# Expert combine moved from vector adds to gate-diagonal matmuls in PSUM, gather semaphores split by tile group, attention start-up loads reordered

A Trainium2 kernel in raw Bass, reviewed for correctness before it was run.

## The reference

~~~python
import numpy as np
import jax
import jax.numpy as jnp
def _softmax(x, axis=-1):
    return jax.nn.softmax(x, axis=axis)
def _gelu(x):
    return jax.nn.gelu(x, approximate=True)
def _silu(x):
    return jax.nn.silu(x)
def _sigmoid(x):
    return jax.nn.sigmoid(x)
def _layernorm(x, axis=-1, eps=1e-05):
    m = jnp.mean(x, axis=axis, keepdims=True)
    v = jnp.var(x, axis=axis, keepdims=True)
    return (x - m) / jnp.sqrt(v + eps)
def _scatter_add(tgt, idx, src, axis=0):
    return tgt.at[idx].add(src)
def _segment_sum(src, seg, n):
    return jax.ops.segment_sum(src, seg, n)
kernel_name = 'mk_seq_postln_d1_jaxref_r8_1b7d3c'
def setup_inputs(seed: int=0):
    np.random.seed(seed)
    _w = jnp.asarray
    def _L0_attn_setup():
        import jax, jax.numpy as jnp
        import numpy as np
        H, P, N, DM = (32, 64, 64, 128)
        DI = H * P
        TH = H * (N // 2)
        DPROJ = 2 * DI + 2 * N + H + TH + H
        def _rms(x, w, eps=1e-05):
            return x * jax.lax.rsqrt(jnp.mean(x * x, -1, keepdims=True) + eps) * w
        key = jax.random.key(seed)
        ks = jax.random.split(key, 5)
        return {'u': jax.random.normal(ks[0], (2, 256, DM), jnp.float32), 'in_proj_w': jax.random.normal(ks[1], (DPROJ, DM), jnp.float32) * (1.0 / np.sqrt(DM)), 'dt_bias': jax.random.normal(ks[2], (H,), jnp.float32), 'A_log': jnp.log(jax.random.uniform(ks[3], (H,), jnp.float32, 1.0, 16.0)), 'D': jnp.ones((H,), jnp.float32), 'B_norm_w': jnp.ones((N,), jnp.float32), 'C_norm_w': jnp.ones((N,), jnp.float32), 'B_bias': jnp.ones((H, N), jnp.float32), 'C_bias': jnp.ones((H, N), jnp.float32), 'norm_w': jnp.ones((DI,), jnp.float32), 'out_proj_w': jax.random.normal(ks[4], (DM, DI), jnp.float32) * (1.0 / np.sqrt(DI))}
    _L0_attn_in = _L0_attn_setup()
    def _L0_ffn_setup():
        import jax, jax.numpy as jnp
        import numpy as np
        TOP_K = 2
        CAP_FACTOR = 1.25
        MIN_CAPACITY = 4
        key = jax.random.key(seed)
        k1, k2, k3, k4 = jax.random.split(key, 4)
        B, T, C, E = (8, 256, 128, 8)
        x = jax.random.normal(k1, (B, T, C), dtype=jnp.float32)
        w_g = jax.random.normal(k2, (E, C), dtype=jnp.float32) * 0.02
        c_fc = jax.random.normal(k3, (E, C, 4 * C), dtype=jnp.float32) * 0.02
        c_proj = jax.random.normal(k4, (E, 4 * C, C), dtype=jnp.float32) * 0.02
        return {'x': x, 'w_g': w_g, 'c_fc': c_fc, 'c_proj': c_proj}
    _L0_ffn_in = _L0_ffn_setup()
    _d = {'L0_attn_u': _L0_attn_in['u'], 'L0_attn_in_proj_w': _L0_attn_in['in_proj_w'], 'L0_attn_dt_bias': _L0_attn_in['dt_bias'], 'L0_attn_A_log': _L0_attn_in['A_log'], 'L0_attn_D': _L0_attn_in['D'], 'L0_attn_B_norm_w': _L0_attn_in['B_norm_w'], 'L0_attn_C_norm_w': _L0_attn_in['C_norm_w'], 'L0_attn_B_bias': _L0_attn_in['B_bias'], 'L0_attn_C_bias': _L0_attn_in['C_bias'], 'L0_attn_norm_w': _L0_attn_in['norm_w'], 'L0_attn_out_proj_w': _L0_attn_in['out_proj_w'], 'L0_ffn_w_g': _L0_ffn_in['w_g'], 'L0_ffn_c_fc': _L0_ffn_in['c_fc'], 'L0_ffn_c_proj': _L0_ffn_in['c_proj']}
    _x0 = _d['L0_attn_u']
    _d['L0_attn_u'] = jax.random.normal(jax.random.fold_in(jax.random.key(seed), 1), (8, 256, 128), dtype=_x0.dtype)
    del _x0
    return _d
def reference(L0_attn_u, L0_attn_in_proj_w, L0_attn_dt_bias, L0_attn_A_log, L0_attn_D, L0_attn_B_norm_w, L0_attn_C_norm_w, L0_attn_B_bias, L0_attn_C_bias, L0_attn_norm_w, L0_attn_out_proj_w, L0_ffn_w_g, L0_ffn_c_fc, L0_ffn_c_proj):
    def _L0_attn_ref(u, in_proj_w, dt_bias, A_log, D, B_norm_w, C_norm_w, B_bias, C_bias, norm_w, out_proj_w):
        import jax, jax.numpy as jnp
        import numpy as np
        H, P, N, DM = (32, 64, 64, 128)
        DI = H * P
        TH = H * (N // 2)
        DPROJ = 2 * DI + 2 * N + H + TH + H
        def _rms(x, w, eps=1e-05):
            return x * jax.lax.rsqrt(jnp.mean(x * x, -1, keepdims=True) + eps) * w
        Bsz, L, _ = u.shape
        proj = u @ in_proj_w.T
        z = proj[..., :DI]
        xin = proj[..., DI:2 * DI]
        Braw = proj[..., 2 * DI:2 * DI + N]
        Craw = proj[..., 2 * DI + N:2 * DI + 2 * N]
        off = 2 * DI + 2 * N
        dt_raw = proj[..., off:off + H]
        theta = proj[..., off + H:off + H + TH].reshape(Bsz, L, H, N // 2)
        lam = jax.nn.sigmoid(proj[..., off + H + TH:])
        dt = jax.nn.softplus(dt_raw + dt_bias)
        A = -jnp.exp(A_log)
        Bm = _rms(Braw, B_norm_w)[:, :, None, :] + B_bias
        Cm = _rms(Craw, C_norm_w)[:, :, None, :] + C_bias
        tc = jnp.cumsum(theta, axis=1)
        cos_t, sin_t = (jnp.cos(tc), jnp.sin(tc))
        def rope(v):
            v1, v2 = (v[..., :N // 2], v[..., N // 2:])
            return jnp.concatenate([v1 * cos_t - v2 * sin_t, v1 * sin_t + v2 * cos_t], -1)
        Bm, Cm = (rope(Bm), rope(Cm))
        xh = xin.reshape(Bsz, L, H, P)
        alpha = jnp.exp(dt * A)
        gamma = lam * dt
        beta = (1.0 - lam) * dt * alpha
        tofirst = lambda a: jnp.moveaxis(a, 1, 0)
        xs = (tofirst(xh), tofirst(Bm), tofirst(Cm), tofirst(alpha), tofirst(gamma), tofirst(beta))
        h0 = jnp.zeros((Bsz, H, P, N), jnp.float32)
        def step(carry, inp):
            h, prevBx = carry
            x_t, B_t, C_t, a_t, g_t, b_t = inp
            Bx = jnp.einsum('bhp,bhn->bhpn', x_t, B_t)
            h = a_t[..., None, None] * h + g_t[..., None, None] * Bx + b_t[..., None, None] * prevBx
            y = jnp.einsum('bhpn,bhn->bhp', h, C_t)
            return ((h, Bx), y)
        _, ys = jax.lax.scan(step, (h0, h0), xs)
        y = jnp.moveaxis(ys, 0, 1)
        y = y + xh * D[None, None, :, None]
        y = y.reshape(Bsz, L, DI)
        y = y * jax.nn.silu(z)
        y = _rms(y, norm_w)
        return y @ out_proj_w.T
    def _L0_ffn_ref(x, w_g, c_fc, c_proj):
        import jax, jax.numpy as jnp
        import numpy as np
        TOP_K = 2
        CAP_FACTOR = 1.25
        MIN_CAPACITY = 4
        B, T, C = x.shape
        E = w_g.shape[0]
        N = B * T
        capacity = max(MIN_CAPACITY, int(CAP_FACTOR * N * TOP_K / E))
        xf = x.reshape(N, C)
        logits = xf @ w_g.T
        top_logits, top_idx = jax.lax.top_k(logits, TOP_K)
        router_probs = jax.nn.softmax(top_logits, axis=-1)
        oh = jax.nn.one_hot(top_idx, E, dtype=jnp.int32)
        oh_t = oh.transpose(1, 0, 2).reshape(TOP_K * N, E)
        pos = jnp.cumsum(oh_t, axis=0).reshape(TOP_K, N, E).transpose(1, 0, 2)
        rank = jnp.sum((pos - 1) * oh, axis=-1)
        valid = rank < capacity
        probs_masked = router_probs * valid.astype(router_probs.dtype)
        rank_c = jnp.clip(rank, 0, capacity - 1)
        contrib = xf[:, None, :] * valid[..., None].astype(xf.dtype)
        buf = jnp.zeros((E, capacity, C), dtype=xf.dtype).at[top_idx, rank_c].add(contrib)
        h = jnp.einsum('ecd,edf->ecf', buf, c_fc)
        h = jnp.square(jax.nn.relu(h))
        expert_out = jnp.einsum('ecf,efd->ecd', h, c_proj)
        gathered = expert_out[top_idx, rank_c]
        out = jnp.sum(gathered * probs_masked[..., None], axis=1)
        return out.reshape(B, T, C)
    x = L0_attn_u
    x = _layernorm(x + _L0_attn_ref(x, L0_attn_in_proj_w, L0_attn_dt_bias, L0_attn_A_log, L0_attn_D, L0_attn_B_norm_w, L0_attn_C_norm_w, L0_attn_B_bias, L0_attn_C_bias, L0_attn_norm_w, L0_attn_out_proj_w), axis=-1)
    x = _layernorm(x + _L0_ffn_ref(x, L0_ffn_w_g, L0_ffn_c_fc, L0_ffn_c_proj), axis=-1)
    return x
_drawn_inputs = setup_inputs
def setup_inputs(seed=0):
    import zlib
    import numpy as np
    out = dict(_drawn_inputs(seed))
    spreads = {'L0_attn_D': (1.0, 0.6),
     'L0_attn_B_norm_w': (1.0, 0.6),
     'L0_attn_C_norm_w': (1.0, 0.6),
     'L0_attn_B_bias': (1.0, 0.6),
     'L0_attn_C_bias': (1.0, 0.6),
     'L0_attn_norm_w': (1.0, 0.2)}
    factors = {'L0_ffn_w_g': 3.229, 'L0_ffn_c_fc': 3.105, 'L0_ffn_c_proj': 2.85}
    for name, (base, spread) in spreads.items():
        noise = np.random.default_rng([zlib.crc32(name.encode()), seed]).standard_normal(out[name].shape)
        drawn = base * np.exp(spread * noise) if base else spread * noise
        out[name] = jnp.asarray(drawn.astype(out[name].dtype))
    for name, factor in factors.items():
        out[name] = (out[name] * factor).astype(out[name].dtype)
    return out
~~~

## The kernel before

This version passed the check below.

Parts that the change does not touch are left out, as marked.

~~~python
from contextlib import ExitStack
import concourse.bass as bass
import numpy as np
from concourse import mybir
F32 = mybir.dt.float32
BF16 = mybir.dt.bfloat16
U32 = mybir.dt.uint32
ALU = mybir.AluOpType
ACT = mybir.ActivationFunctionType
AX = mybir.AxisListType
BATCH, L, DM = 8, 256, 128
H, P, N = 32, 64, 64
DI = H * P
NH = N // 2
TOK = BATCH * L
TP = 128
NT = TOK // TP
TB = L // TP
EXP, TOPK, FF = 8, 2, 4 * DM
CAP = max(4, int(1.25 * TOK * TOPK / EXP))
EPS = 1e-5
HALVES = 2
HU = H // HALVES
HQ = 128 // NH
PU = HU // 2
UNITS = BATCH * HALVES
DU = HU * P
W_S = L + TP
CR = 3 * HU
CN = 64
ROUND = float(1.5 * 2 ** 23)
TWO_PI = float(np.nextafter(np.float32(2 * np.pi), np.float32(0)))
HALF_PI = float(np.float32(np.pi / 2))
NEG = -1e30
def sbuf(nc, stack, name, shape, dt=F32):
    return stack.enter_context(nc.sbuf_tensor(name, shape, dt))
def semaphores(nc, stack, names):
    return {n: stack.enter_context(nc.semaphore(n)) for n in names.split()}
def setup_phase(nc, ins, keep, dram):
    CHUNKS = 4
    TC = TOK // CHUNKS
    st = ExitStack()
    with st:
# ... lines 44 to 78 left out
        ps = [st.enter_context(nc.psum_tensor(f"su_ps{i}", [128, 512], F32)) for i in range(6)]
        pb = [st.enter_context(nc.psum_tensor(f"su_pb{i}", [128, 1024], BF16)) for i in range(2)]
# ... lines 81 to 86 left out
        RW = 2 * N + 4 * H
# ... lines 88 to 125 left out
        def _(pool):
# ... lines 127 to 131 left out
            P_ = nc.gpsimd
# ... lines 133 to 162 left out
        def _(pe):
# ... lines 164 to 201 left out
            for i in range(8):
                if i >= 2:
                    pe.wait_ge(s["su_ct_dve" if i % 2 else "su_ct_act"], 2 * (i // 2))
                for q in range(4):
                    last = nc.tensor.transpose(pb[i % 2][:, q * 128:(q + 1) * 128], cs[:, 2 * i + q % 2, q // 2, :], keep["ident_b"][:])
                last.then_inc(s["su_ct_ps"], 1)
        def decay_rows(eng, copy, i, ready):
            eng.wait_ge(s["su_ct_ps"], i + 1)
# ... lines 210 to 213 left out
        def _(act):
            A = nc.scalar
            def ones_of_heads(i):
                A.activation(keep["rh"][i][64:128], keep["hot"][64:128].unsqueeze(2).to_broadcast([64, HU, L]), ACT.Copy).then_inc(s["su_ones"], 1)
            act.wait_ge(s["su_hot"], 16)
            ones_of_heads(0)
            for p in range(0, NT // 2, 2):
                act.wait_ge(s["su_raw_ps"], p + 1)
                A.activation(raw[:, 2 * p:2 * p + 2, :].rearrange("p a c -> p (a c)"), ps[p % 4][:], ACT.Copy).then_inc(s["su_raw_act"], 1)
            act.wait_ge(s["su_raw_act"], 4)
            act.wait_ge(s["su_raw_dve"], 4)
            A.activation(sq[:].rearrange("p t k n -> p t (k n)"), raw[:, :, BC], ACT.Square).then_inc(s["su_sq"], 1)
            A.activation(sg[:, :, 0, :], raw[:, :, LAM], ACT.Sigmoid).then_inc(s["su_sg"], 1)
            A.activation(sg[:, :, 1, :], raw[:, :, LAM1], ACT.Sigmoid, scale=-1.0).then_inc(s["su_sg"], 1)
            act.wait_ge(s["su_x2"], 2)
            A.activation(ab2[:], x2[:], ACT.Abs).then_inc(s["su_abs"], 1)
            act.wait_ge(s["su_abs"], 1)
            act.wait_ge(s["su_small"], 16 * 8)
            A.activation(expa[:], alog[:], ACT.Exp).then_inc(s["su_expa"], 1)
            A.activation(ab2[:], ab2[:], ACT.Exp, scale=-1.0).then_inc(s["su_ex"], 1)
            act.wait_ge(s["su_ex"], 1)
            A.activation(ab2[:], ab2[:], ACT.Ln, bias=1.0).then_inc(s["su_ln"], 1)
            act.wait_ge(s["su_ms"], 1)
            A.activation(rs[:], nt[:], ACT.Sqrt).then_inc(s["su_rs"], 1)
            act.wait_ge(s["su_scan"], BATCH)
            A.activation(cum[:], cum[:], ACT.Copy, scale=float(1 / (2 * np.pi))).then_inc(s["su_cum"], 1)
            ones_of_heads(1)
            for q in range(4):
                t = slice(q * 512, (q + 1) * 512)
                act.wait_ge(s["su_v_ps"], q + 1)
                A.activation(vT[:, t], ps[q][:], ACT.Copy).then_inc(s["su_vT"], 1)
                A.activation(vN[:, t], ps[q][:], ACT.Copy, scale=-1.0).then_inc(s["su_vN"], 1)
            for i in range(0, 8, 2):
                decay_rows(act, lambda o, i_: A.activation(o, i_, ACT.Copy), i, s["su_ct_act"])
        @blk.vector
        def _(dve):
# ... lines 250 to 254 left out
            V = nc.vector
# ... lines 256 to 272 left out
            link(V.tensor_scalar(ms[:], ss[:], 1.0 / N, EPS, ALU.mult, ALU.add))
            V.reciprocal(nt[:], ms[:]).then_inc(s["su_ms"], 1)
            dve.wait_ge(s["su_ln"], 1)
            dve.wait_ge(s["su_x2"], 2)
# ... lines 277 to 287 left out
            for i in range(NT):
                for k in range(2):
                    V.scalar_tensor_tensor(nb[:, i, k, :], raw[:, i, k * N:(k + 1) * N], rs[:, i, k:k + 1], nw[:, k, :], ALU.mult, ALU.mult).then_inc(s["su_nb"], 1)
            dve.wait_ge(s["su_cA_ps"], 1)
            dve.wait_ge(s["su_set"], 4)
# ... lines 293 to 299 left out
            for k in range(3):
# ... lines 301 to 309 left out
                for a in range(2):
# ... lines 311 to 313 left out
                    else:
                        chain[0] += 1
                        n.then_inc(s["su_dve"], 1)
            V.tensor_scalar(cs[:, :, :, CN:CN + CR], cs[:, :, :, 0:CR], -1.0, None, ALU.mult).then_inc(s["su_cs"], 1)
            dve.wait_ge(s["su_cb"], 1)
            link(V.tensor_reduce(bcd[:], cb[:], AX.X, ALU.add))
# ... lines 320 to 328 left out
            link(V.tensor_tensor(own[:], own[:], gam[:], ALU.mult))
            decay_rows(dve, V.tensor_copy, 5, s["su_ct_dve"])
            link(V.tensor_tensor(own[:], own[:], dsk[:].unsqueeze(1).to_broadcast(tokens), ALU.add))
            decay_rows(dve, V.tensor_copy, 7, s["su_ct_dve"])
def attention_phase(nc, ins, keep, dram):
    AHEAD = 7
    RING = AHEAD + 1
    FIRST = 4
    TURNED = 4
    EARLY = 10
    ROTATED = 3
    ANGLES = HU - 3
    EXPS = [[] for _ in range(HU)]
    for i in range(HU):
        EXPS[FIRST + i * (HU - FIRST) // HU].append(AHEAD + i)
    ROTATE = [[] for _ in range(HU)]
    for i in range(HU):
        ROTATE[TURNED + i * (HU - TURNED) // HU].append(divmod(i, 2))
    TURN = {2 * j + 5: j for j in range(PU - 2)}
    st = ExitStack()
    with st:
# ... lines 350 to 357 left out
        G = sbuf(nc, st, "at_G", [128, 2, W_S])
# ... lines 359 to 364 left out
        pp, pc, pe_ = ([st.enter_context(nc.psum_tensor(f"at_{n}{i}", [128, 512], F32)) for i in range(2)] for n in ("pp", "pc", "pe"))
        py = st.enter_context(nc.psum_tensor("at_py", [128, 512], F32))
        pt = st.enter_context(nc.psum_tensor("at_pt", [128, 512], F32))
# ... lines 368 to 381 left out
        def _(sp):
            def load_sums(b):
                sp.dma_start(cb_[:], dram["cum"][:, bass.ds(b * L, L)]).then_inc(s["cum_in"], 16)
            def load_u(b):
                sp.dma_start(ub[:], ins["uT"][:, bass.ds(b * L, L)]).then_inc(s["u_in"], 16)
            def load_rows(b):
                for d in range(2):
                    sp.dma_start(v[d * N:(d + 1) * N], dram["v"][:, :, bass.ds(b * L, L)].rearrange("k r t -> r k t")).then_inc(s["v_in"], 16)
            def load_decays(par, b, heads, arrived):
                for h in heads:
                    sp.dma_start(rh[par][h:CR:HU, h, :], dram["cT"][par, h:CR:HU, bass.ds(b * L, L)]).then_inc(s[arrived], 16)
            def duplicate(a, g):
                sp.wait_ge(s["sc_ok"], 4 * a + 2 * g + 2)
                for c in range(2):
# ... lines 396 to 408 left out
                    sp.wait_ge(s["th_ps"], 2 * (n + 2))
                    load_sums(bn + 1)
                    sp.wait_ge(s["z_ps"], 4 * (n + 2))
                    load_u(bn + 1)
                    sp.wait_ge(s["rope_ok"], PU * (n + 2))
                    load_rows(bn + 1)
            load_rows(0)
            load_decays(0, 0, range(EARLY), "rh_early")
            duplicate(0, 0)
            load_decays(0, 0, range(EARLY, HU), "rh_late")
            duplicate(0, 1)
            slots(sp, slot)
        @blk.tensor
        def _(pe):
            def angles(a, par, b, g):
                if g == 0 and not first(b):
                    pe.wait_ge(s["cum_in"], 16 * b)
                if not first(a):
                    pe.wait_ge(s["zc_ok"], 4 * a + g - 1)
                for k in range(2):
                    j = par * HU // HQ + 2 * g + k
                    last = nc.tensor.matmul(pp[g][:, k * L:(k + 1) * L], w_theta[:, j * 128:(j + 1) * 128], cb_[:],
                                            start=True, stop=True)
                last.then_inc(s["th_ps"], 1)
            def project(a, par, b, q, w_, ready, done, before):
                tt, c = divmod(q, 2)
                if q < 2:
                    pe.wait_ge(s[before], 2 * a + q + 1 if before == "r_ok" else 4 * a + q + 3)
                else:
                    pe.wait_ge(s[done], 4 * a + q - 1)
# ... lines 439 to 442 left out
            def decay(n, par, b, h):
                if first(n):
                    if h in (0, EARLY):
                        pe.wait_ge(s["rh_late" if h else "rh_early"], 16 * (HU - EARLY if h else EARLY))
                elif h == 0:
                    pe.wait_ge(s[f"rh_in{par}"], 16 * HU * (b + par))
# ... lines 449 to 453 left out
                nc.tensor.matmul(e[:, L:W_S], LS[:, par, bass.ds(b * L + TP, TP)], rh[par][:, h, TP:L], start=True, stop=False)
                nc.tensor.matmul(e[:, L:W_S], identb[:], mask[:], start=False, stop=True).then_inc(s["e_ps"], 1)
            def scores(n, h):
                j, k = divmod(h, 2)
# ... lines 458 to 464 left out
            def output(n, par, h):
# ... lines 466 to 475 left out
                nc.tensor.matmul(y[:, 1], g[:, TP:L], xw[:, par, 0, c], start=True, stop=False)
                nc.tensor.matmul(y[:, 1], g[:, L:W_S], xw[:, par, 1, c], start=False, stop=True).then_inc(s["y_ps"], 1)
            def turn(n, j):
                pe.wait_ge(s["y2_ok"], PU * n + j + 1)
# ... lines 480 to 483 left out
                for tt in range(TB):
                    last = nc.tensor.transpose(pt[:, tt * TP:(tt + 1) * TP], yz[:, tt, j * 128:(j + 1) * 128], ident[:])
                last.then_inc(s["t_ps"], 1)
            def project_out(n, par):
                pe.wait_ge(s["t_ok"], PU * n + PU)
                for k in range(PU):
                    last = nc.tensor.matmul(pt[:, 0:L], w_out[:, par * PU + k, :], yT[:, k, :], start=(k == 0), stop=(k == PU - 1))
                last.then_inc(s["o_ps"], 1)
            def slot(n, par, bn, ba, bc):
                a, pa = n + 1, 1 - par
# ... lines 494 to 535 left out
        def _(act):
            def angles(a, g):
# ... lines 538 to 542 left out
                act.wait_ge(s["abs_ok"], 2 * a + g + 1)
                nc.scalar.activation(sine, sine, ACT.Sin, scale=-TWO_PI).then_inc(s["sc_ok"], 1)
                nc.scalar.activation(cosine, cosine, ACT.Sin, scale=-TWO_PI, bias=keep["half_pi"][:, 0:1]).then_inc(s["sc_ok"], 1)
            def keep_x(a, pa, q):
                tt, c = divmod(q, 2)
                act.wait_ge(s["x_ps"], 4 * a + q + 1)
                if q == 0 and not first(a) and not (isinstance(a, int) and a == 1):
                    act.wait_ge(s["y1_ok"], PU * (a - 1))
                nc.scalar.activation(xo[:, pa, tt, c * 512:(c + 1) * 512], pp[q % 2][:], ACT.Copy).then_inc(s["xs_ok"], 1)
            def keep_z(a, pa, q):
                tt, c = divmod(q, 2)
# ... lines 554 to 660 left out
        def _(dve):
            V = nc.vector
# ... lines 663 to 671 left out
            def rotate(a, pa, b, j, which):
                J = pa * PU + j
# ... lines 674 to 682 left out
                if which:
                    last.then_inc(s["rope_ok"], 1)
            def rotate_first(j):
                rotate(0, 0, 0, j, 0)
# ... lines 687 to 689 left out
            def weigh(n, h):
# ... lines 691 to 694 left out
                V.tensor_tensor(G[:, h % 2], pc[h % 2][:, 0:W_S], ex[:, h % RING], ALU.mult).then_inc(s["g_ok"], 1)
            def gate(n, par, j, parts=(0, 1)):
                if 0 in parts:
                    add_own(n, par, j)
# ... lines 699 to 754 left out
def moe_phase(nc, ins, keep, dram, out):
    KF = FF // 128
    CT = CAP // 128
    G = [(0, (CT + 1) // 2), ((CT + 1) // 2, CT)]
    WG = (G[0][1] - G[0][0]) * 128
    QT = 4
    NQ = EXP * CT
    NK = TOPK * NT
    assert CAP % 128 == 0 and WG <= 512 and TOPK * TOK == 4096
    st = ExitStack()
    with st:
# ... lines 766 to 807 left out
        fetch = sbuf(nc, st, "mo_fetch", [128, NQ], U32)
        send = sbuf(nc, st, "mo_send", [128, NQ], U32)
        gate = sbuf(nc, st, "mo_gate", [128, 2, NT])
        xs = sbuf(nc, st, "mo_xs", [128, 2, CT, DM])
        xsT = sbuf(nc, st, "mo_xsT", [128, 2, WG])
        hr = sbuf(nc, st, "mo_hr", [128, 2, WG])
        hh = sbuf(nc, st, "mo_hh", [128, 2, KF, WG])
        ys = sbuf(nc, st, "mo_ys", [128, 2, CT, DM])
        gy = sbuf(nc, st, "mo_gy", [128, NT, 2, DM])
        pu = [st.enter_context(nc.psum_tensor(f"mo_pu{i}", [128, 512], F32)) for i in range(4)]
        pd = [st.enter_context(nc.psum_tensor(f"mo_pd{i}", [128, 4, DM], F32)) for i in range(2)]
        px = [st.enter_context(nc.psum_tensor(f"mo_px{i}", [128, 512], F32)) for i in range(2)]
        s = semaphores(nc, st, "m_at_ps m_in m_zero m_zeroed m_dve m_rr m_rr_sq m_ms m_rs m_stat m_x1 m_xt_ps m_xt m_lg_ps m_oh m_rk_ps m_e m_e2 "
                               "m_pr m_isp m_ist m_idt m_tb_ps m_fetch m_send m_x1_out w_in0 w_in1 xs_in0 xs_in1 tr_ps xt_ok up_ps relu_ok h_ok "
                               "dn_ps ys_ok y_out0 y_out1 m_var m_std m_norm m_out m_store m_gy0 m_gy1 m_gy2 m_gy3 m_u0 m_u1 m_u2 m_u3")
        blk = st.enter_context(nc.Block())
        x1d, back = dram["x1"], dram["back"]
        @blk.sync
        def _(sp):
            for q in range(NT // QT):
                sp.dma_start(u[:, QT * q:QT * (q + 1), :], ins["u"].rearrange("(t p) c -> p t c", p=128)[:, QT * q:QT * (q + 1), :]).then_inc(s[f"m_u{q}"], 16)
            for dst, src in ((wg[:], ins["w_g"][:, :]), (low[:], ins["low"][:, :]), (places[:], ins["places"]), (tiles[:], ins["tiles"]),
                             (ids[:], ins["ids"]), (pref[:], ins["pref"].partition_broadcast(128)), (base[:], ins["base"].partition_broadcast(128))):
                sp.dma_start(dst, src).then_inc(s["m_in"], 16)
# ... lines 832 to 834 left out
            def load_weights(e, k):
                sp.dma_start(w1[:, k], ins["c_fc"][bass.ds(e, 1)].rearrange("o c f -> (o c) f")).then_inc(s[f"w_in{k}"], 16)
                sp.dma_start(w2[:, k], ins["c_proj"][bass.ds(e, 1)].rearrange("o (k p) c -> p (o k) c", p=128)).then_inc(s[f"w_in{k}"], 16)
            load_weights(0, 0)
            load_weights(1, 1)
            for q in range(NT // QT):
                sp.wait_ge(s["m_x1"], QT * (q + 1))
                sp.dma_start(x1d[q * QT * 128:(q + 1) * QT * 128, :].rearrange("(t p) c -> p t c", p=128), xr[:, QT * q:QT * (q + 1), :]).then_inc(s["m_x1_out"], 16)
            with sp.Fori(0, EXP // 2 - 1) as h:
                for k in range(2):
                    e = 2 * h + k
                    sp.wait_ge(s["dn_ps"], 2 * e + 2)
                    load_weights(e + 2, k)
            sp.wait_ge(s["m_x1_out"], 16 * (NT // QT))
            sp.wait_ge(s["y_out0"], 16 * CT * EXP // 2)
            sp.wait_ge(s["y_out1"], 16 * CT * EXP // 2)
            for q in range(NT // QT):
                for k in range(TOPK):
                    r = (k * NT + QT * q) * 128
                    sp.dma_start(gy[:, QT * q:QT * (q + 1), k, :], back[r:r + QT * 128, :].rearrange("(t p) c -> p t c", p=128)).then_inc(s[f"m_gy{q}"], 16)
            for q in range(NT // QT):
                sp.wait_ge(s["m_out"], QT * (q + 1))
                sp.dma_start(out.rearrange("(t p) c -> p t c", p=128)[:, QT * q:QT * (q + 1), :], xc[:, QT * q:QT * (q + 1), :]).then_inc(s["m_store"], 16)
            sp.wait_ge(s["m_store"], 16 * (NT // QT))
        @blk.gpsimd
        def _(pool):
            nc.gpsimd.memset(zero[:], 0.0).then_inc(s["m_zero"], 1)
            nc.gpsimd.memset(oneb[:], 1.0).then_inc(s["m_e"], 1)
            nc.gpsimd.memset(notf[:], 1.0).then_inc(s["m_e"], 1)
            pool.wait_ge(s["m_e"], 2)
            nc.gpsimd.memset(notf[:, :, 0:1], 0.0).then_inc(s["m_e"], 1)
            pool.wait_ge(s["m_ist"], 1)
            pool.wait_ge(s["m_in"], 16 * 7)
            nc.gpsimd.tensor_tensor(idt[:, :, 1, :], ist[:], ids[:, 1].unsqueeze(2).to_broadcast([128, NK, NQ]), ALU.mult).then_inc(s["m_idt"], 1)
            def gather(e):
                for t in range(CT):
                    i = e * CT + t
                    nc.gpsimd.indirect_dma_start(xs[:, e % 2, t, :], None, x1d[:, :], bass.IndirectOffsetOnAxis(ap=fetch[:, i:i + 1], axis=0),
                                                 bounds_check=TOK - 1, oob_is_err=False).then_inc(s[f"xs_in{e % 2}"], 16)
            def scatter(e):
                for g in range(2):
                    pool.wait_ge(s["ys_ok"], 2 * e + g + 1)
                    for t in range(*G[g]):
                        i = e * CT + t
                        nc.gpsimd.indirect_dma_start(back[:, :], bass.IndirectOffsetOnAxis(ap=send[:, i:i + 1], axis=0), ys[:, e % 2, t, :], None,
                                                     bounds_check=TOPK * TOK - 1, oob_is_err=False).then_inc(s[f"y_out{e % 2}"], 16)
            pool.wait_ge(s["m_fetch"], 1)
            pool.wait_ge(s["m_x1_out"], 16 * (NT // QT))
            gather(0)
            gather(1)
            pool.wait_ge(s["m_send"], 1)
            pool.wait_ge(s["m_zeroed"], 16 * (NK // 4))
            for e in range(EXP):
                if e + 2 < EXP:
                    pool.wait_ge(s["tr_ps"], 2 * e + 2)
                    gather(e + 2)
                scatter(e)
        @blk.tensor
        def _(pe):
            def router(q):
# ... lines 895 to 898 left out
                if q == 3:
                    last.then_inc(s["m_lg_ps"], 1)
            for i in range(NT):
                last = nc.tensor.transpose(pu[i // 4][:, (i % 4) * 128:(i % 4 + 1) * 128], keep["att"][:, i * 128:(i + 1) * 128],
                                           keep["ident"][:])
                if i % 4 == 3:
                    last.then_inc(s["m_at_ps"], 1)
            for q in range(4):
                pe.wait_ge(s["m_x1"], 4 * q + 4)
                for i in range(4 * q, 4 * q + 4):
                    last = nc.tensor.transpose(pu[q][:, (i % 4) * 128:(i % 4 + 1) * 128], xr[:, i, :], keep["ident"][:])
                last.then_inc(s["m_xt_ps"], 1)
                if q:
                    router(q - 1)
# ... lines 913 to 916 left out
            nc.tensor.matmul(px[1][:, 256:512], oneb[:], ohb[:].rearrange("p k e t -> p (k e t)"), start=True, stop=True).then_inc(s["m_rk_ps"], 1)
            pe.wait_ge(s["m_idt"], 2)
            for i in range(NK):
                pe.wait_ge(s["m_isp"], i + 1)
                last = nc.tensor.matmul(px[0][:, 0:2 * NQ], isp[:, i, :], idt[:, i].rearrange("p a q -> p (a q)"), start=(i == 0), stop=(i == NK - 1))
            last.then_inc(s["m_tb_ps"], 1)
            pe.wait_ge(s["m_send"], 1)
            def turn(e, k, g, start):
                i = 2 * e + g
                if g == 0:
                    pe.wait_ge(s[f"xs_in{k}"], 16 * CT if start else 8 * CT * (e - k) + 16 * CT)
                if not start:
                    pe.wait_ge(s["xt_ok"], i - 1)
                for t in range(*G[g]):
                    c = (t - G[g][0]) * 128
                    last = nc.tensor.transpose(px[g][:, c:c + 128], xs[:, k, t, :], keep["ident"][:])
                last.then_inc(s["tr_ps"], 1)
            def up(e, k, g, start):
                i = 2 * e + g
                w = (G[g][1] - G[g][0]) * 128
                if g == 0:
                    pe.wait_ge(s[f"w_in{k}"], 32 if start else 16 * (e - k) + 32)
                pe.wait_ge(s["xt_ok"], i + 1)
                for f in range(KF):
                    if not start:
                        pe.wait_ge(s["relu_ok"], KF * (i - 1) + f + 1)
                    nc.tensor.matmul(pu[f][:, 0:w], w1[:, k, f * 128:(f + 1) * 128], xsT[:, g, 0:w], start=True, stop=True).then_inc(s["up_ps"], 1)
            def down(e, k, g, start):
                i = 2 * e + g
                if not start:
                    pe.wait_ge(s["ys_ok"], i - 1)
                pe.wait_ge(s["h_ok"], KF * (i + 1))
                for t in range(G[g][1] - G[g][0]):
                    for f in range(KF):
                        last = nc.tensor.matmul(pd[g][:, t, :], hh[:, g, f, t * 128:(t + 1) * 128], w2[:, k, f, :],
                                                start=(f == 0), stop=(f == KF - 1))
                last.then_inc(s["dn_ps"], 1)
            def pair(h, end):
                start = isinstance(h, int) and h == 0
# ... lines 956 to 960 left out
                            up(2 * h + k + g, (k + g) % 2, 1 - g, False)
                        down(2 * h + k, k, g, start and k == 0)
            turn(0, 0, 0, True)
            turn(0, 0, 1, True)
            up(0, 0, 0, True)
            pair(0, False)
            with pe.Fori(1, EXP // 2 - 1) as h:
                pair(h, False)
            pair(EXP // 2 - 1, True)
        @blk.scalar
        def _(act):
            act.wait_ge(s["m_rr"], 1)
            nc.scalar.activation(rr[:], t1[:], ACT.Sqrt).then_inc(s["m_rr_sq"], 1)
            def root(q):
                c = slice(QT * q, QT * (q + 1))
                act.wait_ge(s["m_ms"], q + 1)
                nc.scalar.activation(rs[:, c], t1[:, c], ACT.Sqrt).then_inc(s["m_rs"], 1)
            root(0)
            for q in range(NT // QT):
# ... lines 980 to 982 left out
                for i in range(QT * q, QT * (q + 1)):
                    nc.scalar.activation(xr[:, i, :], xc[:, i, :], ACT.Identity, scale=rs[:, i:i + 1], bias=nm[:, i:i + 1]).then_inc(s["m_x1"], 1)
            act.wait_ge(s["m_e2"], 1)
            nc.scalar.activation(pr[:, 1], pr[:, 0], ACT.Exp).then_inc(s["m_pr"], 1)
            def relus(e, g, start):
                i = 2 * e + g
                w = (G[g][1] - G[g][0]) * 128
                for f in range(KF):
                    act.wait_ge(s["up_ps"], KF * i + f + 1)
                    if not (start and f < 2):
                        act.wait_ge(s["h_ok"], KF * i + f - 1)
                    nc.scalar.activation(hr[:, f % 2, 0:w], pu[f][:, 0:w], ACT.Relu).then_inc(s["relu_ok"], 1)
            def leave(e, k, g):
                act.wait_ge(s["dn_ps"], 2 * e + g + 1)
                if g == 0 and not (isinstance(e, int) and e < 2):
                    act.wait_ge(s[f"y_out{k}"], 8 * CT * (e - k))
                nc.scalar.activation(ys[:, k, G[g][0]:G[g][1], :], pd[g][:, 0:G[g][1] - G[g][0], :], ACT.Copy).then_inc(s["ys_ok"], 1)
            def pair(h, end):
                for k in range(2):
                    for g in range(2):
                        if not (end and k == 1 and g == 1):
                            relus(2 * h + k + g, 1 - g, False)
                        leave(2 * h + k, k, g)
            relus(0, 0, True)
            pair(0, False)
            with act.Fori(1, EXP // 2 - 1) as h:
                pair(h, False)
            pair(EXP // 2 - 1, True)
            def last_root(q):
                c = slice(QT * q, QT * (q + 1))
                act.wait_ge(s["m_var"], q + 1)
                nc.scalar.activation(rs[:, c], t1[:, c], ACT.Sqrt).then_inc(s["m_std"], 1)
            last_root(0)
            for q in range(NT // QT):
                if q + 1 < NT // QT:
                    last_root(q + 1)
                act.wait_ge(s["m_norm"], q + 1)
                for i in range(QT * q, QT * (q + 1)):
                    nc.scalar.activation(xc[:, i, :], u[:, i, :], ACT.Identity, scale=rs[:, i:i + 1], bias=nm[:, i:i + 1]).then_inc(s["m_out"], 1)
        @blk.vector
        def _(dve):
            V = nc.vector
            chain = [0]
            def link(ins_):
                chain[0] += 1
                ins_.then_inc(s["m_dve"], 1)
                dve.wait_ge(s["m_dve"], chain[0])
            def newton(r, c):
                link(V.tensor_tensor(t1[:, c], r[:, c], r[:, c], ALU.mult))
                link(V.tensor_tensor(t1[:, c], t1[:, c], tot[:, c], ALU.mult))
                link(V.tensor_scalar(t1[:, c], t1[:, c], -0.5, 1.5, ALU.mult, ALU.add))
                link(V.tensor_tensor(r[:, c], r[:, c], t1[:, c], ALU.mult))
            def run_of(instructions):
                for n in instructions:
                    chain[0] += 1
                    n.then_inc(s["m_dve"], 1)
                dve.wait_ge(s["m_dve"], chain[0])
            def moments(x, lo, hi, ready):
                run_of(V.bn_stats(bs[:, i, :], x[:, i, :]) for i in range(lo, hi))
                run_of(V.bn_aggr(mv[:, i, :], bs[:, i, :]) for i in range(lo, hi))
                link(V.tensor_scalar(tot[:, lo:hi], mv[:, lo:hi, 1], EPS, None, ALU.add))
                V.reciprocal(t1[:, lo:hi], tot[:, lo:hi]).then_inc(ready, 1)
            def shift(lo, hi, ready):
                V.scalar_tensor_tensor(nm[:, lo:hi], mv[:, lo:hi, 0], -1.0, rs[:, lo:hi], ALU.mult, ALU.mult).then_inc(ready, 1)
            sv = keep["ssq"][:].rearrange("p (b f t) -> p b t f", f=2 * HALVES, t=TB)
            link(V.tensor_reduce(tot[:].rearrange("p (b t) -> p b t", t=TB), sv, AX.X, ALU.add))
            link(V.tensor_scalar(tot[:], tot[:], 1.0 / DI, EPS, ALU.mult, ALU.add))
            V.reciprocal(t1[:], tot[:]).then_inc(s["m_rr"], 1)
            dve.wait_ge(s["m_rr_sq"], 1)
            newton(rr, slice(0, NT))
            def residual(q):
                dve.wait_ge(s["m_at_ps"], q + 1)
                dve.wait_ge(s[f"m_u{q}"], 16)
                run_of(V.scalar_tensor_tensor(xc[:, i, :], pu[q][:, (i % 4) * 128:(i % 4 + 1) * 128], rr[:, i:i + 1], u[:, i, :], ALU.mult, ALU.add)
                       for i in range(4 * q, 4 * q + 4))
                moments(xc, 4 * q, 4 * q + 4, s["m_ms"])
            def norm(q):
                dve.wait_ge(s["m_rs"], q + 1)
                newton(rs, slice(4 * q, 4 * q + 4))
                shift(4 * q, 4 * q + 4, s["m_stat"])
            def turned(q):
                dve.wait_ge(s["m_xt_ps"], q + 1)
                V.tensor_copy(x1T[:, q * 512:(q + 1) * 512], pu[q][:]).then_inc(s["m_xt"], 1)
            residual(0)
            residual(1)
# ... lines 1068 to 1090 left out
            V.tensor_copy(ohb[:].rearrange("p k e t -> p k t e"), oh[:]).then_inc(s["m_oh"], 1)
            V.tensor_tensor(pr[:, 0], m12[:, 1], m12[:, 0], ALU.subtract).then_inc(s["m_e2"], 1)
            dve.wait_ge(s["m_rk_ps"], 1)
            dve.wait_ge(s["m_e"], 3)
# ... lines 1095 to 1113 left out
            V.tensor_tensor(ist[:], tiles[:].unsqueeze(1).to_broadcast([128, NK, NQ]), at_[:].rearrange("p k t -> p (k t)").unsqueeze(2).to_broadcast([128, NK, NQ]),
                            ALU.is_equal).then_inc(s["m_ist"], 1)
            dve.wait_ge(s["m_ist"], 1)
            V.tensor_tensor(idt[:, :, 0, :], ist[:], ids[:, 0].unsqueeze(2).to_broadcast([128, NK, NQ]), ALU.mult).then_inc(s["m_idt"], 1)
            for i in range(NK):
                V.tensor_scalar(isp[:, i, :], places[:], ap[:, i // NT, i % NT:i % NT + 1], None, ALU.is_equal).then_inc(s["m_isp"], 1)
            dve.wait_ge(s["m_tb_ps"], 1)
            link(V.tensor_copy(tz[:], px[0][:, NQ:2 * NQ]))
            link(V.tensor_tensor(tb[:], px[0][:, 0:NQ], tz[:], ALU.add))
            link(V.tensor_scalar(tz[:], tb[:], float(TOK), -float(TOK), ALU.is_gt, ALU.mult))
            link(V.scalar_tensor_tensor(tz[:], tb[:], -1.0, tz[:], ALU.add, ALU.add))
            V.tensor_scalar(fetch[:], tz[:], 0.0, None, ALU.max).then_inc(s["m_fetch"], 1)
            dve.wait_ge(s["m_fetch"], 1)
            link(V.tensor_scalar(tz[:], tb[:], 0.0, float(TOPK * TOK + 1), ALU.is_equal, ALU.mult))
            V.scalar_tensor_tensor(send[:], tb[:], -1.0, tz[:], ALU.add, ALU.add).then_inc(s["m_send"], 1)
            dve.wait_ge(s["m_pr"], 1)
            link(V.tensor_scalar(km[:], pr[:, 1], 1.0, None, ALU.add))
            link(V.reciprocal(pr[:, 0], km[:]))
            link(V.tensor_tensor(pr[:, 1], pr[:, 1], pr[:, 0], ALU.mult))
            link(V.tensor_tensor(gate[:], pr[:], val[:], ALU.mult))
            def take(e, g, start):
                i = 2 * e + g
                w = (G[g][1] - G[g][0]) * 128
                dve.wait_ge(s["tr_ps"], i + 1)
                if not start:
                    dve.wait_ge(s["up_ps"], KF * (i - 1))
                V.tensor_copy(xsT[:, g, 0:w], px[g][:, 0:w]).then_inc(s["xt_ok"], 1)
            def squares(e, g, start):
                i = 2 * e + g
                w = (G[g][1] - G[g][0]) * 128
                if not start:
                    dve.wait_ge(s["dn_ps"], i - 1)
                for f in range(KF):
                    dve.wait_ge(s["relu_ok"], KF * i + f + 1)
                    V.tensor_tensor(hh[:, g, f, 0:w], hr[:, f % 2, 0:w], hr[:, f % 2, 0:w], ALU.mult).then_inc(s["h_ok"], 1)
            def pair(h, end):
                start = isinstance(h, int) and h == 0
# ... lines 1151 to 1154 left out
                        if not (end and k == 1 and g == 1):
                            squares(2 * h + k + g, 1 - g, start and k == 0 and g == 0)
            take(0, 0, True)
            take(0, 1, True)
            squares(0, 0, True)
            pair(0, False)
            with dve.Fori(1, EXP // 2 - 1) as h:
                pair(h, False)
            pair(EXP // 2 - 1, True)
            def gathered(q):
                lo, hi = QT * q, QT * (q + 1)
                dve.wait_ge(s[f"m_gy{q}"], 16 * TOPK)
                for k in range(TOPK):
                    run_of(V.scalar_tensor_tensor(u[:, i, :], gy[:, i, k, :], gate[:, k, i:i + 1], (u if k else xr)[:, i, :], ALU.mult, ALU.add)
                           for i in range(lo, hi))
                moments(u, lo, hi, s["m_var"])
            def last_norm(q):
                dve.wait_ge(s["m_std"], q + 1)
                newton(rs, slice(QT * q, QT * (q + 1)))
                shift(QT * q, QT * (q + 1), s["m_norm"])
            gathered(0)
            for q in range(1, NT // QT):
                gathered(q)
                last_norm(q - 1)
            last_norm(NT // QT - 1)
def build(nc, ins, out):
    st = ExitStack()
    with st:
        keep = {
            "w_theta": sbuf(nc, st, "w_theta", [128, H * NH]),
            "w_x": sbuf(nc, st, "w_x", [128, DI]),
            "w_z": sbuf(nc, st, "w_z", [128, DI]),
# ... lines 1187 to 1198 left out
        dram = {
            "cum": nc.dram_tensor("scratch_cum", [128, TOK], F32, kind="Internal").ap(),
            "cT": nc.dram_tensor("scratch_cT", [HALVES, CR, TOK], BF16, kind="Internal").ap(),
            "x1": nc.dram_tensor("scratch_x1", [TOK, DM], F32, kind="Internal").ap(),
            "back": nc.dram_tensor("scratch_back", [TOPK * TOK, DM], F32, kind="Internal").ap(),
            "v": nc.dram_tensor("scratch_v", [4, N, TOK], F32, kind="Internal").ap(),
# ... lines 1205 to 1215 left out
def kernel(L0_attn_u, L0_attn_in_proj_w, L0_attn_dt_bias, L0_attn_A_log, L0_attn_D, L0_attn_B_norm_w, L0_attn_C_norm_w,
# ... lines 1217 to 1264 left out
    ins = {k: nc.dram_tensor(f"in_{k}", a.shape, mybir.dt.from_np(a.dtype), kind="ExternalInput").ap() for k, a in arrays.items()}
    out = nc.dram_tensor("out", [TOK, DM], F32, kind="ExternalOutput").ap()
# ... lines 1267 to 1270 left out
~~~

## The change

The final sum of the residual and the two gated expert outputs moves from the vector engine to the tensor engine. ScalarE builds `diag` matrices by scaling the identity with each token's gate, and three matmuls per token tile accumulate `xr + g0*y0 + g1*y1` in the idle `pu` banks, from which the layer norm reads directly. The gathers signal each tile group on its own semaphore, so transposes of the first group can start before the second has landed. In attention start-up, fewer decay rows are loaded early and both sine/cosine duplications are issued ahead of the late decay rows.

~~~diff
--- before.py
+++ after.py
@@ -334,9 +334,9 @@
     AHEAD = 7
     RING = AHEAD + 1
     FIRST = 4
     TURNED = 4
-    EARLY = 10
+    EARLY = 8
     ROTATED = 3
     ANGLES = HU - 3
     EXPS = [[] for _ in range(HU)]
     for i in range(HU):
@@ -414,10 +414,10 @@
                     load_rows(bn + 1)
             load_rows(0)
             load_decays(0, 0, range(EARLY), "rh_early")
             duplicate(0, 0)
+            duplicate(0, 1)
             load_decays(0, 0, range(EARLY, HU), "rh_late")
-            duplicate(0, 1)
             slots(sp, slot)
         @blk.tensor
         def _(pe):
             def angles(a, par, b, g):
@@ -813,14 +813,15 @@
         hr = sbuf(nc, st, "mo_hr", [128, 2, WG])
         hh = sbuf(nc, st, "mo_hh", [128, 2, KF, WG])
         ys = sbuf(nc, st, "mo_ys", [128, 2, CT, DM])
         gy = sbuf(nc, st, "mo_gy", [128, NT, 2, DM])
+        diag = sbuf(nc, st, "mo_diag", [128, NT, 2, DM])
         pu = [st.enter_context(nc.psum_tensor(f"mo_pu{i}", [128, 512], F32)) for i in range(4)]
         pd = [st.enter_context(nc.psum_tensor(f"mo_pd{i}", [128, 4, DM], F32)) for i in range(2)]
         px = [st.enter_context(nc.psum_tensor(f"mo_px{i}", [128, 512], F32)) for i in range(2)]
         s = semaphores(nc, st, "m_at_ps m_in m_zero m_zeroed m_dve m_rr m_rr_sq m_ms m_rs m_stat m_x1 m_xt_ps m_xt m_lg_ps m_oh m_rk_ps m_e m_e2 "
-                               "m_pr m_isp m_ist m_idt m_tb_ps m_fetch m_send m_x1_out w_in0 w_in1 xs_in0 xs_in1 tr_ps xt_ok up_ps relu_ok h_ok "
-                               "dn_ps ys_ok y_out0 y_out1 m_var m_std m_norm m_out m_store m_gy0 m_gy1 m_gy2 m_gy3 m_u0 m_u1 m_u2 m_u3")
+                               "m_pr m_isp m_ist m_idt m_tb_ps m_fetch m_gate m_send m_x1_out w_in0 w_in1 xs_in00 xs_in01 xs_in10 xs_in11 tr_ps xt_ok up_ps relu_ok h_ok "
+                               "dn_ps ys_ok y_out0 y_out1 m_var m_std m_norm m_out m_store m_gy0 m_gy1 m_gy2 m_gy3 m_diag m_sum_ps m_u0 m_u1 m_u2 m_u3")
         blk = st.enter_context(nc.Block())
         x1d, back = dram["x1"], dram["back"]
         @blk.sync
         def _(sp):
@@ -866,12 +867,13 @@
             pool.wait_ge(s["m_ist"], 1)
             pool.wait_ge(s["m_in"], 16 * 7)
             nc.gpsimd.tensor_tensor(idt[:, :, 1, :], ist[:], ids[:, 1].unsqueeze(2).to_broadcast([128, NK, NQ]), ALU.mult).then_inc(s["m_idt"], 1)
             def gather(e):
-                for t in range(CT):
-                    i = e * CT + t
-                    nc.gpsimd.indirect_dma_start(xs[:, e % 2, t, :], None, x1d[:, :], bass.IndirectOffsetOnAxis(ap=fetch[:, i:i + 1], axis=0),
-                                                 bounds_check=TOK - 1, oob_is_err=False).then_inc(s[f"xs_in{e % 2}"], 16)
+                for g in range(2):
+                    for t in range(*G[g]):
+                        i = e * CT + t
+                        nc.gpsimd.indirect_dma_start(xs[:, e % 2, t, :], None, x1d[:, :], bass.IndirectOffsetOnAxis(ap=fetch[:, i:i + 1], axis=0),
+                                                     bounds_check=TOK - 1, oob_is_err=False).then_inc(s[f"xs_in{e % 2}{g}"], 16)
             def scatter(e):
                 for g in range(2):
                     pool.wait_ge(s["ys_ok"], 2 * e + g + 1)
                     for t in range(*G[g]):
@@ -922,10 +924,10 @@
             last.then_inc(s["m_tb_ps"], 1)
             pe.wait_ge(s["m_send"], 1)
             def turn(e, k, g, start):
                 i = 2 * e + g
-                if g == 0:
-                    pe.wait_ge(s[f"xs_in{k}"], 16 * CT if start else 8 * CT * (e - k) + 16 * CT)
+                nt = G[g][1] - G[g][0]
+                pe.wait_ge(s[f"xs_in{k}{g}"], 16 * nt if start else 8 * nt * (e - k) + 16 * nt)
                 if not start:
                     pe.wait_ge(s["xt_ok"], i - 1)
                 for t in range(*G[g]):
                     c = (t - G[g][0]) * 128
@@ -966,8 +968,18 @@
             pair(0, False)
             with pe.Fori(1, EXP // 2 - 1) as h:
                 pair(h, False)
             pair(EXP // 2 - 1, True)
+            pe.wait_ge(s["m_diag"], NK)
+            pe.wait_ge(s["relu_ok"], 2 * KF * EXP)
+            for q in range(NT // QT):
+                pe.wait_ge(s[f"m_gy{q}"], 16 * TOPK)
+                for i in range(QT * q, QT * (q + 1)):
+                    o = pu[q][:, (i % QT) * DM:(i % QT + 1) * DM]
+                    nc.tensor.matmul(o, keep["ident"][:], xr[:, i, :], start=True, stop=False)
+                    nc.tensor.matmul(o, diag[:, i, 0, :], gy[:, i, 0, :], start=False, stop=False)
+                    last = nc.tensor.matmul(o, diag[:, i, 1, :], gy[:, i, 1, :], start=False, stop=True)
+                last.then_inc(s["m_sum_ps"], 1)
         @blk.scalar
         def _(act):
             act.wait_ge(s["m_rr"], 1)
             nc.scalar.activation(rr[:], t1[:], ACT.Sqrt).then_inc(s["m_rr_sq"], 1)
@@ -1002,8 +1014,12 @@
                     for g in range(2):
                         if not (end and k == 1 and g == 1):
                             relus(2 * h + k + g, 1 - g, False)
                         leave(2 * h + k, k, g)
+            act.wait_ge(s["m_gate"], 1)
+            for i in range(NT):
+                for k in range(TOPK):
+                    nc.scalar.activation(diag[:, i, k, :], keep["ident"][:], ACT.Copy, scale=gate[:, k, i:i + 1]).then_inc(s["m_diag"], 1)
             relus(0, 0, True)
             pair(0, False)
             with act.Fori(1, EXP // 2 - 1) as h:
                 pair(h, False)
@@ -1017,9 +1033,10 @@
                 if q + 1 < NT // QT:
                     last_root(q + 1)
                 act.wait_ge(s["m_norm"], q + 1)
                 for i in range(QT * q, QT * (q + 1)):
-                    nc.scalar.activation(xc[:, i, :], u[:, i, :], ACT.Identity, scale=rs[:, i:i + 1], bias=nm[:, i:i + 1]).then_inc(s["m_out"], 1)
+                    nc.scalar.activation(xc[:, i, :], pu[q][:, (i % QT) * DM:(i % QT + 1) * DM], ACT.Identity,
+                                         scale=rs[:, i:i + 1], bias=nm[:, i:i + 1]).then_inc(s["m_out"], 1)
         @blk.vector
         def _(dve):
             V = nc.vector
             chain = [0]
@@ -1037,9 +1054,9 @@
                     chain[0] += 1
                     n.then_inc(s["m_dve"], 1)
                 dve.wait_ge(s["m_dve"], chain[0])
             def moments(x, lo, hi, ready):
-                run_of(V.bn_stats(bs[:, i, :], x[:, i, :]) for i in range(lo, hi))
+                run_of(V.bn_stats(bs[:, i, :], x(i)) for i in range(lo, hi))
                 run_of(V.bn_aggr(mv[:, i, :], bs[:, i, :]) for i in range(lo, hi))
                 link(V.tensor_scalar(tot[:, lo:hi], mv[:, lo:hi, 1], EPS, None, ALU.add))
                 V.reciprocal(t1[:, lo:hi], tot[:, lo:hi]).then_inc(ready, 1)
             def shift(lo, hi, ready):
@@ -1054,9 +1071,9 @@
                 dve.wait_ge(s["m_at_ps"], q + 1)
                 dve.wait_ge(s[f"m_u{q}"], 16)
                 run_of(V.scalar_tensor_tensor(xc[:, i, :], pu[q][:, (i % 4) * 128:(i % 4 + 1) * 128], rr[:, i:i + 1], u[:, i, :], ALU.mult, ALU.add)
                        for i in range(4 * q, 4 * q + 4))
-                moments(xc, 4 * q, 4 * q + 4, s["m_ms"])
+                moments(lambda i: xc[:, i, :], 4 * q, 4 * q + 4, s["m_ms"])
             def norm(q):
                 dve.wait_ge(s["m_rs"], q + 1)
                 newton(rs, slice(4 * q, 4 * q + 4))
                 shift(4 * q, 4 * q + 4, s["m_stat"])
@@ -1129,9 +1146,9 @@
             dve.wait_ge(s["m_pr"], 1)
             link(V.tensor_scalar(km[:], pr[:, 1], 1.0, None, ALU.add))
             link(V.reciprocal(pr[:, 0], km[:]))
             link(V.tensor_tensor(pr[:, 1], pr[:, 1], pr[:, 0], ALU.mult))
-            link(V.tensor_tensor(gate[:], pr[:], val[:], ALU.mult))
+            V.tensor_tensor(gate[:], pr[:], val[:], ALU.mult).then_inc(s["m_gate"], 1)
             def take(e, g, start):
                 i = 2 * e + g
                 w = (G[g][1] - G[g][0]) * 128
                 dve.wait_ge(s["tr_ps"], i + 1)
@@ -1160,22 +1177,19 @@
             pair(0, False)
             with dve.Fori(1, EXP // 2 - 1) as h:
                 pair(h, False)
             pair(EXP // 2 - 1, True)
-            def gathered(q):
-                lo, hi = QT * q, QT * (q + 1)
-                dve.wait_ge(s[f"m_gy{q}"], 16 * TOPK)
-                for k in range(TOPK):
-                    run_of(V.scalar_tensor_tensor(u[:, i, :], gy[:, i, k, :], gate[:, k, i:i + 1], (u if k else xr)[:, i, :], ALU.mult, ALU.add)
-                           for i in range(lo, hi))
-                moments(u, lo, hi, s["m_var"])
+            def summed(q):
+                lo = QT * q
+                dve.wait_ge(s["m_sum_ps"], q + 1)
+                moments(lambda i: pu[q][:, (i - lo) * DM:(i - lo + 1) * DM], lo, lo + QT, s["m_var"])
             def last_norm(q):
                 dve.wait_ge(s["m_std"], q + 1)
                 newton(rs, slice(QT * q, QT * (q + 1)))
                 shift(QT * q, QT * (q + 1), s["m_norm"])
-            gathered(0)
+            summed(0)
             for q in range(1, NT // QT):
-                gathered(q)
+                summed(q)
                 last_norm(q - 1)
             last_norm(NT // QT - 1)
 def build(nc, ins, out):
     st = ExitStack()
~~~

## The check

The check is the build for the chip, then a run in the instruction-level simulator with its race detector on. The run must end, and the outputs must be finite and agree with the reference within bounds. The ways it can end:

A. it passes
B. a data race: two accesses to the same memory (SBUF, PSUM or DRAM) that nothing orders, a PSUM bank conflict among them
C. a semaphore race: a wait that different increments can meet, or an increment or clear that is not ordered with a wait and can change what the wait sees
D. deadlock or hang: instructions wait on each other for ever, whether the build finds the cycle, the simulator stops, or the run times out
E. NaN or inf turns up in an output or on the way
F. wrong values: finite, but they differ from the reference by more than the check allows
G. a read of memory that was never written or still holds another tile's data, or an access out of bounds
H. the build refuses the kernel: no space, an operand or instruction that the hardware rules do not allow, or a check of the builder such as low-precision accumulation
I. the chip stops the program with an error

## The review, before the run

Sizes: CAP = 640, CT = 5, G = [(0,3),(3,5)], KF = 4, EXP = 8, NT = 16, NK = 32.

**`pu` reuse.** The last readers before the new matmuls are the relus. PE waits `relu_ok >= 2*KF*EXP` = 64. ACT makes 16 `relus` calls of 4 increments each, exactly 64, so every `pu` read is finished. `leave` reads `pd` and `take` reads `px`, which are other banks.

**Accumulation.** Each tile runs three consecutive matmuls, with `start=True` on the first only. The next tile's `start=True` clears written-bits over the whole bank, but the previous group is already closed. The PSUM page of the Trainium skill says bits are cleared and data is kept. `down` already does this on `pd`, with three or two column-blocks to a bank. `diag` is symmetric, so `diag.T @ gy` is the row scaling wanted. `gy` is finite everywhere because `back` is zeroed before the scatters, so zero products cannot make NaN.

**PSUM readers.** `bn_stats` on `pu[q]` follows `m_sum_ps >= q+1`. ACT reads `pu[q]` after `m_norm >= q+1`, which follows DVE's `m_var`, ACT's `m_std`, and `last_norm(q)`. DVE has left the bank by then, and the PE write is ordered through DVE's own wait. PE may be filling `pu[q+1]` meanwhile, but that is a different bank.

**`gate` and `diag`.** The gate product no longer counts in `chain`. It increments `m_gate` instead, and no later DVE instruction reads `gate`, so the chain stays consistent. ACT waits `m_gate >= 1`, writes 32 tiles and raises `m_diag` to 32. PE waits `m_diag >= NK`.

ACT blocks on `m_gate` before its first relu. DVE reaches the gate from `m_pr` (already issued by ACT), `m_tb_ps` and Pool's `m_idt`. None of these needs a relu, so there is no cycle.

**`gy` and `xr`.** PE waits `m_gy{q} >= 32`, matching two loads of 16. `xr` was already awaited on PE through `m_x1` and is not written again. No cycle: `y_out` depends on `down` and ACT's `leave`, and PE issues every `down` before this wait.

**Gather semaphores.** Per buffer and expert, group 0 gets 48 and group 1 gets 32. The wait `8*nt*(e-k)+16*nt` with e-k = 2h is 16·nt·(h+1): 48, 96, 144, 192 and 32, 64, 96, 128. `gather(e+2)` waits `tr_ps >= 2*e+2`, reached only after PE has waited on both groups, so later increments cannot satisfy an earlier wait. All four names are declared.

**Attention start-up.** `rh_early` and `rh_late` now carry 8 loads each. The waits `16*EARLY` and `16*(HU-EARLY)` follow the constant. AHEAD = 7 is below 8, so prologue decays need only early rows and h = 8 falls in the first slot, as h = 10 did.

The new dependency is `rh_late` behind `duplicate(0, 1)`, which waits `sc_ok >= 4`. That comes from ACT's `angles(0, 1)`, fed by PE angle matmuls and DVE reduction. It would deadlock only if those followed a decay with h >= 8. Slot n prepares a = n+1, so the angles for a = 0 belong before slot 0. The prologue lines are not shown, which leaves a small doubt. The two duplications were not separated by a wait before either, apart from the one that `duplicate(0, 1)` itself begins with.

**Space.** `diag` adds 16 KiB per partition. The visible MoE buffers plus the implied ones come to about 110 KiB without `diag`, and `keep` to about 50 KiB, giving roughly 177 KiB with `diag`. The Trainium skill's SBUF page gives about 208 KiB usable. Hidden allocations make this an estimate. All eight PSUM banks keep their owners.

**Operand rules.** `ACT.Copy` with a `[128,1]` scale and `Identity` reading PSUM are ordinary activations. `bn_stats` takes 128 fp32 columns from a single bank. The sum stays fp32.

Least trusted: the hidden start-up order behind `duplicate(0, 1)`, and the SBUF total with `diag`.

A 86%, B 3%, C 2%, D 3%, E 0.5%, F 1.5%, G 0.5%, H 3%, I 0.5%

Forecast: A

## The result

The version passed the check.

## Which parts matter

Each of these was run through the same check:

- the change without its part at lines 1006 to 1021 (from `relus(0, 0, True)`) of the kernel before: deadlocked ("DeadlockException: Deadlock detected! / simulate(): machine quiescent with 29 timeline(s) still parked — deadlock: /   core 0 I-5609: parked on SemWait { wait: SyncWait { sync_type: semaphore, id: 229, ant_name: Some("m_out"), wait_mode: sem_ge_imm, wait_value: Some(4), wait_reg: None }, receive_overhead_ns: 0 }")

## Why

**The combine's supply line.** The new work is a chain across four engines, and the part-run shows that one link of it cannot be dropped. ACT waits `act.wait_ge(s["m_gate"], 1)` and issues NT*TOPK = 32 activations, each with `.then_inc(s["m_diag"], 1)`. PE waits `pe.wait_ge(s["m_diag"], NK)` with NK = 32.

The left-out part begins with this block and reaches the final ACT read of `pu[q]`. Without it nothing raises `m_diag`. In code order:
- PE stands at the `m_diag` wait, after its last `pair` and before the first `m_sum_ps`.
- DVE stands at `m_sum_ps` in `summed(0)`, before `m_var`.
- ACT stands at `m_var` in `last_root(0)`, before any `m_out`.
- SP stands at `sp.wait_ge(s["m_out"], QT * (q + 1))`, which is 4 for q = 0.

The tool prints that SP park, `m_out` with `wait_value: Some(4)`. The other three are read from the code. The deadlock hides what the old read of `u` would have produced.

**No cycle in the full version.** ACT now blocks on `m_gate` before its first relu. DVE reaches the gate product before its first `take`. It needs `m_pr`, which ACT has already issued, and `m_tb_ps`, which needs only router and table work. Placing the `diag` loop above the `pr` exponential would have made DVE wait for `m_pr` behind ACT's own `m_gate` wait (not run).

**Reuse of `pu`.** The `relus` function is called 1 + 4·4 − 1 = 16 times with KF = 4 increments, which gives the 64 of `2 * KF * EXP`. The same order also holds another way: the last `down` waits `h_ok` for 64, and DVE raises each `h_ok` only after the matching `relu_ok`. Dropping the new `relu_ok` wait alone would therefore probably not race (not run).

**Accumulation in one bank.** A bank holds four tiles, and each tile's three matmuls run back to back. The next tile's `start=True` clears the bank's written-bits only after the previous sum is complete, and data stays. Making k the outer loop over the four tiles would leave groups open when a later start clears their bits, so on a chip the next term of such a group would overwrite (not run).

**Readers of the sum.** `bn_stats` reads `pu[q]` after `m_sum_ps` reaches q + 1. ACT reads it after `m_norm` reaches q + 1, when DVE has finished with that bank. PE and DVE may be at work meanwhile, but in banks of a higher q.

**Split gather semaphores.** Group 0 adds 48 and group 1 adds 32 per expert and buffer. The wait `8 * nt * (e - k) + 16 * nt` follows as 48, 96, 144, 192 and 32, 64, 96, 128. `gather(e + 2)` starts after `tr_ps` reaches 2e + 2, so both waits of expert e are behind PE. Letting group 0 wait for 48 on one shared semaphore would have allowed increments of group 1's transfers to fill that count (not run).

**Attention start-up.** `EARLY` = 8 gives 8 early and 8 late loads, and both waits are computed from `EARLY`. The late loads now stand behind `sc_ok` reaching 4. The pass shows no cycle there, but the prologue lines are not printed.

The evidence does not test the start-up reorder or the semaphore split separately, and it gives no figure for free SBUF.

## On a chip

The Trainium skill's page "PSUM — Partial Sum Buffer" says that two engines in one bank and quadrant at once raise an error and can corrupt data. In the printed lines semaphore waits order the uses of `pu[q]` by different engines: the last matmul into a bank raises `m_sum_ps` itself, and ACT's read follows DVE's through `m_norm`. No chip run is shown. How closely the fp32 identity and `diag` matmuls reproduce the old vector adds on a chip rests on nothing shown.

## The review in hindsight

The forecast was right. The deciding steps were counts: 16 `relus` calls times 4 for `relu_ok`, 32 activations for `m_diag`, and 48/32 per expert for the split gathers. Beside these stood the walk showing that ACT's early block on `m_gate` needs no relu. The part-run fits this: with that ACT block gone, SP is parked at `m_out` for 4, where the chain `m_diag`, `m_sum_ps`, `m_var`, `m_std`, `m_norm`, `m_out` would leave it.

One step was right and has a second support that the review did not name: "PE waits `relu_ok >= 2*KF*EXP` = 64 … so every `pu` read is finished." PE's last `down` already waits `h_ok` for 64, and `h_ok` follows `relu_ok` on DVE. The conclusion is the same, and the wait is a second guard.

The two places named as least trusted, the hidden start-up order and the SBUF total, did not fail. The review marked both as resting on unprinted lines, which was fair.

## What to carry to other kernels

When a result moves to another engine, list the new semaphore chain from first producer to final store and count each link. The part-run shows that one missing producer parks the store at the far end, so the printed wait may stand several links from the cause. When several accumulation groups share a PSUM bank, check that each group closes before the next `start=True`. When one DMA semaphore is split by group, recompute each wait over every trip.
